# A change to a kernel

A Trainium2 kernel in raw Bass. Each change is traced through the code before it is run; then its result is given, and at the end why.

## The inputs

From the reference program:

~~~python
kernel_name = 'mk_recurrent_d1_jaxref_r8_5d26f3'
~~~

The reference program's inputs, by name, type and shape:

~~~text
L0_attn_input_states: float32 [1, 1024, 512]
L0_attn_in_proj_w: float32 [18560, 512]
L0_attn_conv_w: float32 [10240, 1, 4]
L0_attn_conv_b: float32 [10240]
L0_attn_dt_bias: float32 [128]
L0_attn_A_log: float32 [128]
L0_attn_D: float32 [128]
L0_attn_norm_w: float32 [8192]
L0_attn_out_w: float32 [512, 8192]
L0_ffn_W_base: float32 [512, 512]
L0_ffn_b_base: float32 [512]
L0_ffn_W_router: float32 [8, 512]
L0_ffn_A: float32 [8, 16, 512]
L0_ffn_B: float32 [8, 512, 16]
~~~

## The kernel

This version passes the check below. Parts that the changes do not touch are left out, as marked.

~~~python
from contextlib import ExitStack
import concourse.bass as bass
from concourse import mybir
ALU = mybir.AluOpType
ACT = mybir.ActivationFunctionType
F32 = mybir.dt.float32
F32R = mybir.dt.float32r
U32 = mybir.dt.uint32
AX = mybir.AxisListType
P = 128
L = 1024
HID = 512
KT = HID // P
H, HP, N, G, K = 128, 64, 128, 8, 4
INTER = H * HP
CS = 128
NC = L // CS
HALF = L // 2
CH = HALF // CS
GH = H // G
NP = INTER // G // P
NT = 2 + 2 * NP
AHEAD = 3
EPS = 1e-5
E_, R_ = 8, 16
# ... lines 26 to 32 stand in the diff
        def sem(name):
            return ctx.enter_context(nc.semaphore(name))
        ps = ctx.enter_context(nc.psum_tensor("pro_ps", [P, 8, 512], F32))
        xin = sb("xin", [P, NC, HID])
        ident, mhalf = c["ident"], c["mhalf"]
# ... lines 38 to 41 left out
        wdt, wdth, wdtl = sb("wdt", [P, KT * P]), sb("wdth", [P, KT * P], F32R), sb("wdtl", [P, KT * P], F32R)
        RA = E_ * R_ + E_
        wra, wrah, wral = sb("wra", [P, KT * RA]), sb("wrah", [P, KT * RA], F32R), sb("wral", [P, KT * RA], F32R)
        wb, wbh, wbl = sb("wb", [P, KT * HID]), sb("wbh", [P, KT * HID], F32R), sb("wbl", [P, KT * HID], F32R)
        bt = sb("bt", [P, HID])
        bb = sb("bb", [P, HID])
        hpar = sb("hpar", [P, 2])
        eA = sb("eA", [P, 1])
        reset = sb("reset", [P, L])
        v, u, w1, lnw, d1, e0, rr = (sb(n, [P, L]) for n in ("dv", "du", "dw", "dln", "dd", "de", "dr"))
        dt, cum = sb("dt", [P, L]), sb("cum", [P, L])
# ... lines 53 to 61 stand in the diff
        sm, rs = sb("sm", [P, NC]), sb("rsm", [P, NC])
        th = sb("fth", [P, 2, HID])
        ff = sb("ff", [P, NC, HID])
        pick = sb("pick", [P, GH])
        s_x = [sem(f"x_loaded{m}") for m in range(NC)]
        s_wd, s_wr, s_wb, s_par, s_bt = (sem(n) for n in ("wdt_in", "wra_in", "wb_in", "par_in", "bt_in"))
        s_const = sem("p_const")
        s_stat, s_ve, s_rstd, s_xn = sem("stat"), sem("ve_s"), sem("rstd_s"), sem("xn")
        s_hi, s_lo = sem("wsplit_hi"), sem("wsplit_lo")
        s_xh, s_xl = sem("xn_hi"), sem("xn_lo")
        s_fill = sem("p_fill")
        s_dv, s_da = sem("dt_dve"), sem("dt_act")
        s_T = sem("T_out")
# ... lines 75 to 90 stand in the diff
            sp.dma_start(xin[:, 0, :], d["x"][0]).then_inc(s_x[0], 16)
            sp.dma_start(wdt[:, :], d["wdt"]).then_inc(s_wd, 16)
            for m in range(1, NC):
                sp.dma_start(xin[:, m, :], d["x"][m]).then_inc(s_x[m], 16)
            sp.dma_start(hpar[:, :], d["hpar"]).then_inc(s_par, 16)
            sp.dma_start(wra[:, :], d["wra"]).then_inc(s_wr, 16)
            sp.dma_start(wb[:, :], d["wb"]).then_inc(s_wb, 16)
            sp.dma_start(bt[:, :], d["bt"]).then_inc(s_bt, 16)
            sp.dma_start(bb[:, :], d["bb"].broadcast_to([P, HID])).then_inc(s_bt, 16)
            for n in range(AHEAD):
                if n >= 2:
# ... lines 102 to 119 stand in the diff
            pool.wait_ge(s_const, 1)
            pool.affine_select(out=ident[:, :], in_=ident[:, :], compare_op=ALU.not_equal, fill=1.0, base=0,
                               pattern=[[-1, P]], channel_multiplier=1).then_inc(s_const, 1)
            pool.memset(mhalf[:, :], -0.5).then_inc(s_const, 1)
# ... lines 124 to 140 left out
            pool.memset(c["tri"][:, :], 1.0).then_inc(s_const, 1)
            pool.memset(c["ones"][:, :], 1.0).then_inc(s_const, 1)
            pool.tensor_tensor(pick[:, :], ident[:, 0:GH], ident[:, GH:2 * GH], ALU.add).then_inc(s_const, 1)
            pool.wait_ge(s_const, 16)
# ... lines 145 to 212 stand in the diff
                act.wait_ge(loaded, 16)
# ... lines 214 to 224 stand in the diff
            act.wait_ge(s_par, 16)
            act.activation(eA[:, :], hpar[:, 1:2], ACT.Exp).then_inc(s_da, 1)
# ... lines 227 to 256 stand in the diff
            def link(ins):
                chain[0] += 1
                ins.then_inc(s_dv, 1)
                dve.wait_ge(s_dv, chain[0])
            for b in range(2):
# ... lines 262 to 268 left out
                dve.tensor_scalar(ve[:, hb], mv[:, hb, 1], EPS, None, ALU.add).then_inc(s_ve, 1)
            for m in range(NC):
# ... lines 271 to 297 stand in the diff
            def route(ins):
                nr[0] += 1
                ins.then_inc(s_rt, 1)
# ... lines 301 to 307 stand in the diff
            route(dve.tensor_tensor(msk[:, :, :], experts, per_token(mif[:, :, 0:1]), ALU.is_equal))
            route(dve.tensor_tensor(tmp[:, :, :], experts, per_token(mif[:, :, 1:2]), ALU.is_equal))
# ... lines 310 to 312 left out
            route(dve.tensor_reduce(sm[:, :], ex[:, :, :], AX.X, ALU.add))
            route(dve.reciprocal(rs[:, :], sm[:, :]))
# ... lines 315 to 328 stand in the diff
            dve.wait_ge(s_stat, 2 * NC + 2)
            dve.scalar_tensor_tensor(dt[:, :], v[:, :], 0.0, rr[:, :], ALU.max, ALU.add).then_inc(s_stat, 1)
# ... lines 331 to 333 left out
            dve.wait_ge(s_const, 5)
            link(dve.tensor_tensor_scan(cum[:, :], reset[:, :], w1[:, :], 0.0, ALU.mult, ALU.add))
# ... lines 336 to 368 stand in the diff
        def two_types(name, shape):
            place = -(-nc.sbuf_base // 32) * 32
            plain = sb(name, shape)
            return plain, nc.alloc_sbuf_tensor_at(name + "_r", shape, F32R, offset=place)
        per, early = {}, {}
        def sem(name, per_group=0, before=0):
            s = ctx.enter_context(nc.semaphore(name))
            per[name], early[name] = per_group, before
# ... lines 377 to 384 stand in the diff
        sT = sb("sTg", [P, 3, NC, GH])
        cdec = sb("cdecg", [P, NC, GH])
        cg = sb("cg", [P, L], F32R)
        raw = sb("raw", [P, K - 1 + L])
        acc = sb("acc", [P, L])
        th = sb("th", [P, L])
        xc = sb("xc", [P, 2, L])
        zb, zb_r = two_types("zb", [P, 2, L])
        xdt = sb("xdt", [P, L])
# ... lines 394 to 400 stand in the diff
        y, y_r = two_types("y", [P, 2, HALF])
        sqb = sb("sqb", [P, 2, HALF])
        sqa = sb("sqa", [P, L])
        varS = sb("varS", [P, NC])
        rs = sb("rs", [P, NC])
        gT, gT_r = two_types("gT", [P, NP, L])
        ow, ow_r = two_types("ow", [P, NP, HID])
        oacc = sb("oacc", [P, NC, HID])
        gh = sb("gh", [P, NP * P], F32R)
        OW_ORDER = (2, 3, 4, 5, 6, 7, 0, 1)
        OW_POOL = 4
        cpar_in, cpar_half = sem("cpar_in", 16), sem("cpar_half", 1)
        cpar_b_in, cpar_b_half = sem("cpar_b_in", 16), sem("cpar_b_half", 1)
        wraw_in = [sem(f"wraw_in{i}", 16 * NT // 2, 16 * ((AHEAD + 1 - i) // 2)) for i in range(2)]
# ... lines 415 to 421 left out
        scores, s_out = sem("scores", 2), sem("scores_out", 2)
# ... lines 423 to 430 stand in the diff
        gated, squared, sq_added = sem("gated", 2 * NP), sem("squared", 2 * NP), sem("sq_added", 2 * NP)
# ... lines 432 to 435 left out
        const, const_dve = sem("const"), sem("const_dve")
# ... lines 437 to 439 left out
        def need(eng, event, g, k, back=0):
            s, name = event
            n = per[name]
            k -= back * n + early[name]
            if isinstance(g, int):
                if g * n + k > 0:
                    eng.wait_ge(s, g * n + k)
            elif n + k > 0:
                eng.wait_ge(s, g * n + k)
        def did(ins, event):
            ins.then_inc(event[0], 1)
        def sl(h):
            return slice(h * HALF, (h + 1) * HALF)
        def bank(b):
# ... lines 454 to 460 stand in the diff
        def ow_low(p):
            return ow_r[:, p, :]
        def g_high(m):
            if m % 4 == 0:
                return gh[:, :]
            if m % 4 == 1:
                return sc_r[:, :]
# ... lines 468 to 486 stand in the diff
                sp.dma_start(cdec[:, :, :], d["cdec"][:, bass.ds(g * GH, GH)].unsqueeze(0)
                             .broadcast_to([P, NC, GH])).then_inc(sc_in[0], 16)
                for s in range(2):
                    sp.dma_start(cg[s * GH:(s + 1) * GH, :].bitcast(F32), d["hl"][s, bass.ds(g * GH, GH), :])\
                        .then_inc(sc_in[0], 16)
                sp.dma_start(dn[:, :, :], d["dn"][g]).then_inc(dn_in[0], 16)
                load_w(g, 5)
                need(sp, conv, g, 3)
                sp.dma_start(cpar_b[:, :], d["cpar_b"][g + 1]).then_inc(cpar_b_in[0], 16)
                need(sp, out_made, g, 0)
                sp.dma_start(ow[:, :, :], d["owt"][g]).then_inc(ow_in[0], 16)
# ... lines 498 to 507 stand in the diff
                    need(sp, x_turned, G, 0)
                if m >= 2:
                    sp.wait_ge(fin_add[0], m - 1)
                sp.dma_start(xc[:, 0, sl(m % 2)], d["g2"][m]).then_inc(fin_in[m % 2][0], 16)
# ... lines 512 to 516 left out
            sp.dma_start(d["out"][NC - 1], th[:, sl((NC - 1) % 2)]).then_inc(fin_st[(NC - 1) % 2][0], 16)
            for i in range(2):
                sp.wait_ge(fin_st[i][0], 16 * NC // 2)
# ... lines 520 to 526 stand in the diff
                need(pool, w_hi, g, n + 1)
                did(pool.tensor_tensor(wl[:, n % 3, :], wraw[:, n % 2, :], wh[:, n % 3, :], ALU.subtract), w_lo)
# ... lines 529 to 558 left out
            def group(g, first):
                if not first:
                    gate(g, NP - 1, 1, 1)
                if not first:
                    add_sq(g, NP - 1, 0, 1)
                    add_sq(g, NP - 1, 1, 1)
                low(g, 3)
                low(g, 4)
                if not first:
                    norm(g, 1)
                low(g, 5)
                need(pool, sc_in, g, 64)
                for p in range(NP):
                    xdl_(g, p, 0)
                    if p:
                        gate(g, p - 1, 1)
                    if 6 + 2 * p < NT + AHEAD:
                        low(g, 6 + 2 * p)
                    xdl_(g, p, 1)
                    if p:
                        add_sq(g, p - 1, 0)
                        add_sq(g, p - 1, 1)
                    if 7 + 2 * p < NT + AHEAD:
                        low(g, 7 + 2 * p)
                    if p == NP - 1:
                        low_out(g, 0)
                        low_out(g, 1)
                    gate(g, p, 0)
                for i in range(2, OW_POOL):
                    low_out(g, i)
# ... lines 589 to 602 left out
        def _(pe):
            def project(g, n, h):
# ... lines 605 to 612 left out
                for k in range(KT):
                    for wt, xt in split_terms(wh, wl, xnh, xnl):
                        mm = pe.matmul(bank(h), wt[:, n % 3, k * P:(k + 1) * P], xt[:, k, sl(h)],
                                       start=i == 0, stop=i == 3 * KT - 1)
                        i += 1
# ... lines 618 to 624 stand in the diff
            def output(g, m, back):
# ... lines 626 to 654 left out
            def turn_x(g, p, h):
# ... lines 656 to 660 left out
                for c in range(CH):
# ... lines 662 to 678 stand in the diff
                    need(pe, s_out, g, 2)
# ... lines 680 to 686 left out
            def intra(g, p, h, back=0):
# ... lines 688 to 692 left out
                for c in range(CH):
                    for a in range(2):
                        mm = pe.matmul(bank(6)[a * HP:(a + 1) * HP, chunk(c)],
# ... lines 696 to 698 left out
            def inter(g, p, h, back=0):
# ... lines 700 to 708 stand in the diff
# ... lines 709 to 731 left out
                for p in range(NP):
# ... lines 733 to 735 left out
                    if p:
                        intra(g, p - 1, 1)
# ... lines 738 to 744 stand in the diff
                    spread_(g, p, 1, 1)
# ... lines 746 to 752 stand in the diff
# ... lines 753 to 764 left out
        def _(act):
# ... lines 766 to 777 left out
            def tanh(g, t):
                need(act, conv, g, 3 * t + 3)
                did(act.activation(th[:, :], acc[:, :], ACT.Tanh), tanh_x)
            def tanh_gate(g, p, h):
                need(act, projected, g, 2 * (3 + 2 * p) + h + 1)
# ... lines 783 to 800 stand in the diff
                did(act.activation(sqb[:, h, :], gT[:, p, sl(h)], ACT.Square), squared)
# ... lines 802 to 830 left out
            def group(g, first):
# ... lines 832 to 862 left out
                for p in range(NP):
                    more = p + 1 < NP
                    if 6 + 2 * p < NT + AHEAD:
# ... lines 866 to 872 stand in the diff
# ... lines 873 to 878 left out
# ... lines 879 to 885 stand in the diff
# ... lines 886 to 899 left out
        def _(dve):
# ... lines 901 to 944 left out
            def carry(g, p, h):
# ... lines 946 to 948 left out
# ... lines 949 to 961 stand in the diff
                        n += 1
            def decayed_scores(g, p, h, a):
                need(dve, decay, g, 4 * p + 2 * h + a + 1)
# ... lines 965 to 979 stand in the diff
                did(dve.tensor_tensor(ow_low(p), ow[:, p, :], ow_high(p), ALU.subtract), ow_lo_dve)
# ... lines 981 to 997 left out
            def group(g, first):
# ... lines 999 to 1033 left out
                for p in range(NP):
# ... lines 1035 to 1048 left out
                    if more:
                        silu(g, 3 + p)
                        silu_gate(g, p + 1, 0)
# ... lines 1052 to 1058 stand in the diff
            low_g(G, 0, 1)
# ... lines 1060 to 1073 left out
def build(nc, d):
    d["hl"] = nc.dram_tensor("cum_parts", (2, H, L), F32).ap()
    d["sT"] = nc.dram_tensor("token_scalars", (G, P, 3 * NC * GH), F32).ap()
    d["cdec"] = nc.dram_tensor("chunk_decays", (NC, H), F32).ap()
    d["g2"] = nc.dram_tensor("ffn_factor", (NC, P, HID), F32).ap()
    with ExitStack() as ctx:
        xnh = ctx.enter_context(nc.sbuf_tensor("xnT_hi", [P, KT, L], F32R))
        xnl = ctx.enter_context(nc.sbuf_tensor("xnT_lo", [P, KT, L], F32R))
        def sb(name, shape, dt=F32):
            return ctx.enter_context(nc.sbuf_tensor(name, shape, dt))
        w = sb("wraw", [P, 2, KT * P]), sb("wh", [P, 3, KT * P], F32R), sb("wl", [P, 3, KT * P], F32R)
        c = {"ident": sb("ident", [P, P]),
# ... lines 1086 to 1095 stand in the diff
        return w.reshape(-1, P, KT, P).transpose(0, 3, 2, 1)
# ... lines 1097 to 1103 left out
    gt, xt, bt, ct = (tiles(t) for t in (gate, xs, b, c))
    pairs = np.stack([xt.reshape(G, NP, P, KT, P), gt.reshape(G, NP, P, KT, P)], 2).reshape(G, 2 * NP, P, KT, P)
    wt = np.concatenate([bt[:, None], ct[:, None], pairs], 1).reshape(G * NT, P, KT * P)
    wt = np.concatenate([wt, np.zeros((AHEAD, P, KT * P), w.dtype)])
# ... lines 1108 to 1114 left out
    dn = np.stack([dcol, a["L0_attn_norm_w"].reshape(G, NP, P)], 1).transpose(0, 3, 1, 2)
# ... lines 1116 to 1137 left out
~~~

## The check

Each version is built for the chip and then run in the instruction-level simulator with its race detector on. The run must end, and the outputs must be finite and agree with the reference within bounds. A version can fail by a data race, a semaphore race, a deadlock, NaN or inf, wrong values, a read of memory that it has not written, or a refusal by the build. The simulator fills memory that was never written with NaN and refuses most reads of bytes that still belong to an earlier tile. The race detector takes semaphore waits and drains, with what follows from them, as order. Queue order serves between TensorE's matmuls and transposes, except in the row-tile case below; on another engine it does not order a compute instruction's write after an earlier compute instruction's read, whatever the distance. It also counts as data races, when nothing orders them, two engines on one PSUM bank and 32-partition quadrant, reads included; two matmuls from different row tiles of one tiling mode into one bank and quadrant; and two Pool instructions in which different Q7 cores both read or both write the same 16 partitions, the cores being counted from each operand's start partition. A wait on an engine's compute instruction covers its earlier compute instructions. Most reads of SBUF or PSUM bytes last written under another tensor's name are refused, padding included.

## Change 1, to the kernel above

~~~diff
--- before.py
+++ after.py
@@ -26,7 +26,7 @@
 LORA_SCALE = 2.0
 def split_terms(hi, lo, xhi, xlo):
     return ((hi, xhi), (hi, xlo), (lo, xhi))
-def prologue(nc, d, xnh, xnl, c, w):
+def prologue(nc, d, xnh, xnl, c, w, stored):
     with ExitStack() as ctx:
         def sb(name, shape, dt=F32):
             return ctx.enter_context(nc.sbuf_tensor(name, shape, dt))
@@ -53,9 +53,10 @@
         chi, clo = sb("chi", [P, L], F32R), sb("clo", [P, L], F32R)
         cdec = sb("cdecp", [P, NC])
         sT = sb("sT", [P, G, 3, NC, GH])
+        hr = sb("hr", [P, NC, RA])
         hs = sb("hs", [P, NC, E_ * R_])
         hwT = sb("hwT", [P, L])
-        lg, mx, ex, msk, tmp = (sb(n, [P, NC, E_]) for n in ("lg", "mx", "ex", "msk", "tmp8"))
+        mx, ex, msk, tmp = (sb(n, [P, NC, E_]) for n in ("mx", "ex", "msk", "tmp8"))
         mi = sb("mi", [P, NC, E_], U32)
         mif = sb("mif", [P, NC, E_])
         iot = sb("iot", [P, E_])
@@ -75,16 +76,27 @@
         s_ra, s_rt, s_rx = sem("ra_out"), sem("route"), sem("route_exp")
         s_hw = sem("hwT_out")
         s_ff, s_th, s_f2 = sem("ff_sum"), sem("ff_tanh"), sem("ff_done")
-        s_st = sem("p_store")
         s_base = sem("ffn_base")
         s_aw, s_ah, s_al = [sem("ahead_in0"), sem("ahead_in1")], sem("ahead_hi"), sem("ahead_lo")
         block = ctx.enter_context(nc.Block())
-        FX, FD, FR, FF, FT, FH, FL = 0, 8, 10, 18, 26, 32, 34
-        def bank(f):
-            return ps[:, f % 8, :]
+        order = ([("x", m, m) for m in range(NC)]
+                 + [("dt", h, h) for h in range(2)]
+                 + [("router", m, (m + 2) % 8) for m in range(NC)]
+                 + [("base", m, m + 2) for m in range(6)]
+                 + [("hT", f, f) for f in range(2)]
+                 + [("ffn", m, m + 2) for m in range(6)]
+                 + [("T", 0, 0), ("T", 1, 1)]
+                 + [("base", 6, 2), ("ffn", 6, 2), ("T", 2, 0), ("T", 3, 1)]
+                 + [("base", 7, 3), ("ffn", 7, 3), ("T", 4, 0), ("T", 5, 1)])
+        number = {(kind, i): n for n, (kind, i, _) in enumerate(order)}
+        bank_of = {(kind, i): b for kind, i, b in order}
+        def bank(kind, i):
+            return ps[:, bank_of[kind, i], :]
+        def made(eng, kind, i):
+            eng.wait_ge(s_fill, number[kind, i] + 1)
         def lo_part(dve, m):
             dve.wait_ge(s_xh, m + 1)
-            dve.tensor_tensor(xnl[:, :, m * P:(m + 1) * P], bank(FX + m).rearrange("p (k t) -> p k t", k=KT),
+            dve.tensor_tensor(xnl[:, :, m * P:(m + 1) * P], bank("x", m).rearrange("p (k t) -> p k t", k=KT),
                               xnh[:, :, m * P:(m + 1) * P], ALU.subtract).then_inc(s_xl, 1)
         @block.sync
         def _(sp):
@@ -102,18 +114,17 @@
                     sp.wait_ge(s_al, n - 1)
                 sp.dma_start(w[0][:, n % 2, :], d["wt"][n]).then_inc(s_aw[n % 2], 16)
             sp.wait_ge(s_da, 4)
-            sp.dma_start(d["hl"][0], chi[:, :].bitcast(F32)).then_inc(s_st, 16)
+            sp.dma_start(d["hl"][0], chi[:, :].bitcast(F32)).then_inc(stored, 16)
             sp.wait_ge(s_dv, 14)
-            sp.dma_start(d["hl"][1], clo[:, :].bitcast(F32)).then_inc(s_st, 16)
+            sp.dma_start(d["hl"][1], clo[:, :].bitcast(F32)).then_inc(stored, 16)
             sp.wait_ge(s_da, 6)
-            sp.dma_start(d["cdec"].rearrange("c h -> h c"), cdec[:, :], allow_slow_non_contiguous=True).then_inc(s_st, 16)
+            sp.dma_start(d["cdec"].rearrange("c h -> h c"), cdec[:, :], allow_slow_non_contiguous=True).then_inc(stored, 16)
             sp.wait_ge(s_T, 6)
             sp.dma_start(d["sT"].rearrange("g p a -> p g a"),
-                         sT[:, :, :, :, :].rearrange("p g a c h -> p g (a c h)")).then_inc(s_st, 16)
+                         sT[:, :, :, :, :].rearrange("p g a c h -> p g (a c h)")).then_inc(stored, 16)
             for m in range(NC):
                 sp.wait_ge(s_f2, m + 1)
-                sp.dma_start(d["g2"][m], ff[:, m, :]).then_inc(s_st, 16)
-            sp.wait_ge(s_st, 16 * (4 + NC))
+                sp.dma_start(d["g2"][m], ff[:, m, :]).then_inc(stored, 16)
         @block.gpsimd
         def _(pool):
             pool.memset(ident[:, :], 0.0).then_inc(s_const, 1)
@@ -145,68 +156,69 @@
             pool.affine_select(out=c["tri"][:, :], in_=c["tri"][:, :], compare_op=ALU.is_ge, fill=0.0, base=0,
                                pattern=[[1, P]], channel_multiplier=-1).then_inc(s_const, 1)
             pool.tensor_copy(c["one_head"][:, :], pick[:, :]).then_inc(s_const, 1)
-            pool.tensor_copy(c["two_heads"][:, :, :].rearrange("p n (a q) -> p (n a) q", a=2),
-                             pick[:, :].unsqueeze(2).broadcast_to([P, GH, HP])).then_inc(s_const, 1)
         @block.tensor
         def _(pe):
-            pe.wait_ge(s_const, 2)
-            for m in range(NC):
+            def three(out, terms):
+                for i, (wt, xt) in enumerate(terms):
+                    mm = pe.matmul(out, wt, xt, start=i == 0, stop=i == 3 * KT - 1)
+                return mm
+            def turn(out, srcs):
+                for c, src in enumerate(srcs):
+                    mm = pe.transpose(out[:, c * P:(c + 1) * P], src, ident[:, :])
+                return mm
+            def x_(m):
+                if m == 0:
+                    pe.wait_ge(s_const, 2)
                 pe.wait_ge(s_xn, m + 1)
-                for k in range(KT):
-                    mm = pe.transpose(bank(FX + m)[:, k * P:(k + 1) * P], xin[:, m, k * P:(k + 1) * P], ident[:, :])
-                mm.then_inc(s_fill, 1)
-            pe.wait_ge(s_lo, 1)
-            pe.wait_ge(s_xl, NC)
-            for h in range(2):
-                i = 0
-                for k in range(KT):
-                    for wt, xt in split_terms(wdth, wdtl, xnh, xnl):
-                        mm = pe.matmul(bank(FD + h), wt[:, k * P:(k + 1) * P], xt[:, k, h * HALF:(h + 1) * HALF],
-                                       start=i == 0, stop=i == 3 * KT - 1)
-                        i += 1
-                mm.then_inc(s_fill, 1)
-            pe.wait_ge(s_lo, 2)
-            for m in range(NC):
+                return turn(bank("x", m), [xin[:, m, k * P:(k + 1) * P] for k in range(KT)])
+            def dt_(h):
+                if h == 0:
+                    pe.wait_ge(s_lo, 1)
+                    pe.wait_ge(s_xl, NC)
+                return three(bank("dt", h), [(wt[:, k * P:(k + 1) * P], xt[:, k, h * HALF:(h + 1) * HALF])
+                                             for k in range(KT) for wt, xt in split_terms(wdth, wdtl, xnh, xnl)])
+            def router_(m):
+                if m == 0:
+                    pe.wait_ge(s_lo, 2)
                 if m == 6:
                     pe.wait_ge(s_dv, 4)
-                i = 0
-                for k in range(KT):
-                    for wt, xt in split_terms(wrah, wral, xnh, xnl):
-                        mm = pe.matmul(bank(FR + m)[:, 0:RA], xt[:, k, m * P:(m + 1) * P],
-                                       wt[:, k * RA:(k + 1) * RA], start=i == 0, stop=i == 3 * KT - 1)
-                        i += 1
-                mm.then_inc(s_fill, 1)
-            pe.wait_ge(s_lo, 3)
-            for m in range(NC):
-                pe.wait_ge(s_ra, 2 * (m + 1))
-                i = 0
-                for k in range(KT):
-                    for wt, xt in split_terms(wbh, wbl, xnh, xnl):
-                        mm = pe.matmul(bank(FF + m), xt[:, k, m * P:(m + 1) * P], wt[:, k * HID:(k + 1) * HID],
-                                       start=i == 0, stop=i == 3 * KT - 1)
-                        i += 1
-                mm.then_inc(s_fill, 1)
-            pe.wait_ge(s_dv, 16)
-            pe.wait_ge(s_da, 5)
-            for f in range(6):
-                src = (rr, dt, d1)[f // 2]
-                pe.wait_ge(s_base, f + 1)
-                for c in range(CH):
-                    cc = (f % 2) * CH + c
-                    mm = pe.transpose(bank(FT + f)[:, c * P:(c + 1) * P], src[:, cc * P:(cc + 1) * P], ident[:, :])
-                mm.then_inc(s_fill, 1)
-            pe.wait_ge(s_rt, 11 + 2 * NC)
-            for f in range(2):
-                pe.wait_ge(s_base, 6 + f + 1)
-                for c in range(CH):
-                    mm = pe.transpose(bank(FH + f)[:, c * P:(c + 1) * P], hs[:, f * CH + c, :], ident[:, :])
-                mm.then_inc(s_fill, 1)
-            pe.wait_ge(s_T, 6)
-            pe.wait_ge(s_hw, 2)
-            pe.wait_ge(s_bt, 32)
-            for m in range(NC):
-                pe.matmul(bank(FL + m), hwT[:, m * P:(m + 1) * P], bt[:, :], start=True, stop=True)\
-                    .then_inc(s_fill, 1)
+                return three(bank("router", m)[:, 0:RA], [(xt[:, k, m * P:(m + 1) * P], wt[:, k * RA:(k + 1) * RA])
+                                                          for k in range(KT)
+                                                          for wt, xt in split_terms(wrah, wral, xnh, xnl)])
+            def base_(m):
+                if m == 0:
+                    pe.wait_ge(s_lo, 3)
+                if m < 6:
+                    pe.wait_ge(s_ra, m + 1)
+                else:
+                    pe.wait_ge(s_ff, m - 5)
+                for i, (k, wt, xt) in enumerate((k, wt, xt) for k in range(KT)
+                                                for wt, xt in split_terms(wbh, wbl, xnh, xnl)):
+                    mm = pe.matmul(bank("base", m), xt[:, k, m * P:(m + 1) * P], wt[:, k * HID:(k + 1) * HID],
+                                   start=i == 0, stop=False)
+                return mm
+            def hT_(f):
+                if f == 0:
+                    pe.wait_ge(s_rt, 10 + 2 * NC)
+                    pe.wait_ge(s_ra, NC)
+                return turn(bank("hT", f), [hs[:, f * CH + c, :] for c in range(CH)])
+            def ffn_(m):
+                if m == 0:
+                    pe.wait_ge(s_hw, 2)
+                    pe.wait_ge(s_bt, 32)
+                return pe.matmul(bank("ffn", m), hwT[:, m * P:(m + 1) * P], bt[:, :], start=False, stop=True)
+            def T_(f):
+                if f == 0:
+                    pe.wait_ge(s_dv, 16)
+                    pe.wait_ge(s_da, 5)
+                    pe.wait_ge(s_hw, 2)
+                if f >= 2:
+                    pe.wait_ge(s_T, f - 1)
+                return turn(bank("T", f), [(cum, dt, d1)[f // 2][:, cc * P:(cc + 1) * P]
+                                           for cc in range((f % 2) * CH, (f % 2 + 1) * CH)])
+            steps = {"x": x_, "dt": dt_, "router": router_, "base": base_, "hT": hT_, "ffn": ffn_, "T": T_}
+            for kind, i, _ in order:
+                steps[kind](i).then_inc(s_fill, 1)
         @block.scalar
         def _(act):
             def hi(n, dst, src, loaded):
@@ -214,11 +226,16 @@
                 act.copy(dst[:, :], src[:, :]).then_inc(s_hi, 1)
             hi(0, wdth, wdt, s_wd)
             for m in range(NC):
-                act.wait_ge(s_fill, m + 1)
+                made(act, "x", m)
                 act.copy(xnh[:, :, m * P:(m + 1) * P],
-                         bank(FX + m).rearrange("p (k t) -> p k t", k=KT)).then_inc(s_xh, 1)
+                         bank("x", m).rearrange("p (k t) -> p k t", k=KT)).then_inc(s_xh, 1)
             hi(1, wrah, wra, s_wr)
             hi(2, wbh, wb, s_wb)
+            def tanh(m):
+                act.wait_ge(s_ff, m + 1)
+                if m >= 2:
+                    act.wait_ge(s_f2, m - 1)
+                act.activation(th[:, m % 2, :], ff[:, m, :], ACT.Tanh, scale=0.5).then_inc(s_th, 1)
             def ahead(n):
                 act.wait_ge(s_aw[n % 2], 16 * (n // 2 + 1))
                 act.copy(w[1][:, n, :], w[0][:, n % 2, :]).then_inc(s_ah, 1)
@@ -227,30 +244,26 @@
             act.wait_ge(s_dv, 4)
             act.activation(u[:, :], u[:, :], ACT.Exp, scale=-1.0).then_inc(s_da, 1)
             for m in range(NC):
-                act.wait_ge(s_fill, FR + m + 1)
-                act.wait_ge(s_ra, 2 * m + 1)
-                act.copy(hs[:, m, :], bank(FR + m)[:, 0:E_ * R_]).then_inc(s_ra, 1)
+                made(act, "router", m)
+                act.copy(hr[:, m, :], bank("router", m)[:, 0:RA]).then_inc(s_ra, 1)
                 if m == 3:
                     act.wait_ge(s_dv, 5)
                     act.activation(lnw[:, :], w1[:, :], ACT.Ln).then_inc(s_da, 1)
             act.wait_ge(s_rt, 2 * NC + 1)
             act.activation(ex[:, :, :], ex[:, :, :], ACT.Exp).then_inc(s_rx, 1)
+            for n in range(AHEAD):
+                ahead(n)
+            for f in range(2):
+                made(act, "hT", f)
+                act.copy(hwT[:, f * HALF:(f + 1) * HALF], bank("hT", f)).then_inc(s_hw, 1)
             act.wait_ge(s_dv, 13)
             act.copy(chi[:, :], cum[:, :]).then_inc(s_da, 1)
-            act.wait_ge(s_dv, 17)
+            act.wait_ge(s_dv, 16)
             act.activation(d1[:, :], d1[:, :], ACT.Exp).then_inc(s_da, 1)
             act.activation(cdec[:, :], cum[:, :].rearrange("p (c t) -> p c t", t=CS)[:, :, CS - 1], ACT.Exp)\
                 .then_inc(s_da, 1)
-            for f in range(2):
-                act.wait_ge(s_fill, FH + f + 1)
-                act.copy(hwT[:, f * HALF:(f + 1) * HALF], bank(FH + f)).then_inc(s_hw, 1)
-            for n in range(AHEAD):
-                ahead(n)
             for m in range(NC):
-                act.wait_ge(s_ff, m + 1)
-                if m >= 2:
-                    act.wait_ge(s_f2, m - 1)
-                act.activation(th[:, m % 2, :], ff[:, m, :], ACT.Tanh, scale=0.5).then_inc(s_th, 1)
+                tanh(m)
         @block.vector
         def _(dve):
             chain = [0]
@@ -271,27 +284,26 @@
                 dve.wait_ge(s_rstd, 1 + 2 * m // NC)
                 dve.tensor_scalar(xin[:, m, :], xin[:, m, :], mv[:, m, 0:1], rstd[:, m:m + 1],
                                   ALU.subtract, ALU.mult).then_inc(s_xn, 1)
-                if m:
-                    lo_part(dve, m - 1)
-            lo_part(dve, NC - 1)
+            for m in range(NC):
+                lo_part(dve, m)
             dve.wait_ge(s_par, 16)
             for h in range(2):
                 sl = slice(h * HALF, (h + 1) * HALF)
-                dve.wait_ge(s_fill, FD + h + 1)
-                link(dve.tensor_scalar(v[:, sl], bank(FD + h), hpar[:, 0:1], None, ALU.add))
+                made(dve, "dt", h)
+                link(dve.tensor_scalar(v[:, sl], bank("dt", h), hpar[:, 0:1], None, ALU.add))
                 link(dve.scalar_tensor_tensor(u[:, sl], v[:, sl], -1.0, v[:, sl], ALU.mult, ALU.max))
             dve.wait_ge(s_da, 2)
             link(dve.tensor_scalar(w1[:, :], u[:, :], 1.0, None, ALU.add))
             link(dve.tensor_scalar(d1[:, :], w1[:, :], 1.0, None, ALU.subtract))
             link(dve.tensor_scalar(e0[:, :], d1[:, :], 0.0, None, ALU.is_equal))
+            link(dve.tensor_tensor(d1[:, :], d1[:, :], e0[:, :], ALU.add))
+            link(dve.reciprocal(rr[:, :], d1[:, :]))
+            lg = hr[:, :, E_ * R_:RA]
             for m in range(NC):
-                dve.wait_ge(s_fill, FR + m + 1)
-                if m:
-                    dve.wait_ge(s_ra, 2 * m)
-                dve.tensor_copy(lg[:, m, :], bank(FR + m)[:, E_ * R_:RA]).then_inc(s_ra, 1)
-                dve.wait_ge(s_ra, 2 * m + 1)
+                dve.wait_ge(s_ra, m + 1)
                 dve.max(mx[:, m, :], lg[:, m, :]).then_inc(s_rt, 1)
-                dve.wait_ge(s_rt, 2 * m + 1)
+            for m in range(NC):
+                dve.wait_ge(s_rt, m + 1)
                 dve.max_index(mi[:, m, :], mx[:, m, :], lg[:, m, :]).then_inc(s_rt, 1)
             dve.wait_ge(s_rt, 2 * NC)
             nr = [2 * NC]
@@ -301,7 +313,7 @@
                 dve.wait_ge(s_rt, nr[0])
             def per_token(x):
                 return x.broadcast_to([P, NC, E_])
-            route(dve.tensor_tensor(ex[:, :, :], lg[:, :, :], per_token(mx[:, :, 0:1]), ALU.subtract))
+            route(dve.tensor_tensor(ex[:, :, :], lg, per_token(mx[:, :, 0:1]), ALU.subtract))
             route(dve.tensor_copy(mif[:, :, :], mi[:, :, :]))
             dve.wait_ge(s_const, 13)
             experts = iot[:, :].unsqueeze(1).broadcast_to([P, NC, E_])
@@ -315,14 +327,13 @@
             route(dve.tensor_scalar(rs[:, :], rs[:, :], LORA_SCALE, None, ALU.mult))
             route(dve.tensor_tensor(ex[:, :, :], ex[:, :, :],
                                     rs[:, :].unsqueeze(2).broadcast_to([P, NC, E_]), ALU.mult))
-            dve.wait_ge(s_ra, 2 * NC)
-            hv = hs[:, :, :].rearrange("p m (e r) -> p (m e) r", r=R_)
-            route(dve.tensor_tensor(hv, hv, ex[:, :, :].rearrange("p m e -> p (m e)").unsqueeze(2)
-                                    .broadcast_to([P, NC * E_, R_]), ALU.mult))
+            for m in range(NC):
+                i = dve.tensor_tensor(hs[:, m, :].rearrange("p (e r) -> p e r", r=R_),
+                                      hr[:, m, 0:E_ * R_].rearrange("p (e r) -> p e r", r=R_),
+                                      ex[:, m, :].unsqueeze(2).broadcast_to([P, E_, R_]), ALU.mult)
+            route(i)
             dve.wait_ge(s_da, 3)
             link(dve.tensor_tensor(lnw[:, :], lnw[:, :], e0[:, :], ALU.add))
-            link(dve.tensor_tensor(d1[:, :], d1[:, :], e0[:, :], ALU.add))
-            link(dve.reciprocal(rr[:, :], d1[:, :]))
             dve.tensor_tensor(lnw[:, :], lnw[:, :], u[:, :], ALU.mult).then_inc(s_stat, 1)
             dve.wait_ge(s_stat, 2 * NC + 1)
             dve.tensor_tensor(rr[:, :], rr[:, :], lnw[:, :], ALU.mult).then_inc(s_stat, 1)
@@ -336,33 +347,37 @@
             dve.wait_ge(s_da, 4)
             link(dve.tensor_tensor(clo[:, :], cum[:, :], chi[:, :], ALU.subtract))
             link(dve.tensor_tensor(cum[:, :], chi[:, :], clo[:, :], ALU.add))
-            link(dve.tensor_copy(rr[:, :], cum[:, :]))
             cc = cum[:, :].rearrange("p (c t) -> p c t", t=CS)
             link(dve.tensor_tensor(d1[:, :].rearrange("p (c t) -> p c t", t=CS),
                                    cc[:, :, CS - 1:CS].broadcast_to([P, NC, CS]), cc, ALU.subtract))
-            for m in range(NC):
-                dve.wait_ge(s_fill, FF + m + 1)
-                if m == 0:
-                    dve.wait_ge(s_bt, 32)
-                dve.tensor_tensor(ff[:, m, :], bank(FF + m), bb[:, :], ALU.add).then_inc(s_base, 1)
-            for f in range(6):
-                dve.wait_ge(s_fill, FT + f + 1)
+            def take_T(f):
+                made(dve, "T", f)
                 q, c0 = f // 2, (f % 2) * CH
                 for c in range(CH):
                     i = dve.tensor_copy(sT[:, :, q, c0 + c, :],
-                                        bank(FT + f)[:, c * P:(c + 1) * P].rearrange("p (g h) -> p g h", h=GH))
+                                        bank("T", f)[:, c * P:(c + 1) * P].rearrange("p (g h) -> p g h", h=GH))
                 i.then_inc(s_T, 1)
+            def take_ffn(m):
+                made(dve, "ffn", m)
+                dve.tensor_tensor(ff[:, m, :], bank("ffn", m), bb[:, :], ALU.add).then_inc(s_ff, 1)
             def factor(m):
                 dve.wait_ge(s_th, m + 1)
                 dve.scalar_tensor_tensor(ff[:, m, :], th[:, m % 2, :], 1.0, ff[:, m, :],
                                          ALU.add, ALU.mult).then_inc(s_f2, 1)
-            for m in range(NC):
-                dve.wait_ge(s_fill, FL + m + 1)
-                dve.tensor_tensor(ff[:, m, :], bank(FL + m), ff[:, m, :], ALU.add).then_inc(s_ff, 1)
+            dve.wait_ge(s_bt, 32)
+            for m in range(6):
+                take_ffn(m)
                 if m:
                     factor(m - 1)
+            for m in range(6, NC):
+                take_T(2 * m - 12)
+                take_T(2 * m - 11)
+                take_ffn(m)
+                factor(m - 1)
+            take_T(4)
+            take_T(5)
             factor(NC - 1)
-def mixer(nc, d, xnh, xnl, c, w):
+def mixer(nc, d, xnh, xnl, c, w, stored):
     with ExitStack() as ctx:
         def sb(name, shape, dt=F32):
             return ctx.enter_context(nc.sbuf_tensor(name, shape, dt))
@@ -377,8 +392,7 @@
             return s, name
         ps = ctx.enter_context(nc.psum_tensor("ps", [P, 8, 512], F32))
         wraw, wh, wl = w
-        ident, tri, ones, mhalf, one_head, two_heads = (
-            c[n] for n in ("ident", "tri", "ones", "mhalf", "one_head", "two_heads"))
+        ident, tri, ones, mhalf, one_head = (c[n] for n in ("ident", "tri", "ones", "mhalf", "one_head"))
         cpar_b = sb("cpar_b", [P, K + 1])
         cpar = sb("cpar", [P, NP + 1, K + 1])
         dn = sb("dn", [P, 2, NP])
@@ -394,7 +408,7 @@
         ct = sb("ct", [P, L])
         btok, btok_r = two_types("btok", [P, L])
         xdl, xdl_r = two_types("xdl", [P, L])
-        prev = sb("prev", [P, NC, P])
+        prev = sb("prev", [P, NC - 1, P])
         lm, lm_r = two_types("lm", [P, 4, HALF])
         sc, sc_r = two_types("sc", [P, L])
         e2, e2_r = two_types("e2", [P, 2, HALF])
@@ -423,8 +437,8 @@
         b_turned, b_out = sem("b_turned", 2), sem("b_out", 2)
         x_turned, xdt_done, xdl_done = sem("x_turned", 2 * NP), sem("xdt_done", 2 * NP), sem("xdl_done", 2 * NP)
         chunk_states, state_step = sem("chunk_states", 2 * NP), sem("state_step", 13 * NP)
-        spread, lag = sem("spread", 6 * NP), sem("lag", 4 * NP)
-        decay, e_done = sem("decay", 4 * NP), sem("e_done", 2 * NP)
+        spread, lag = sem("spread", 4 * NP), sem("lag", 4 * NP)
+        decay, e_done = sem("decay", 4 * NP), sem("e_done", 4 * NP)
         m_done = sem("m_done", 4 * NP)
         y_intra, y_inter = sem("y_intra", 2 * NP), sem("y_inter", 2 * NP)
         inter_scaled, y_sum, y_done = sem("inter_scaled", 2 * NP), sem("y_sum", 2 * NP), sem("y_done", 2 * NP)
@@ -454,7 +468,6 @@
             return ps[:, b, :]
         def chunk(c):
             return slice(c * CS, (c + 1) * CS)
-        SPREAD = {(0, 0): 0, (0, 1): 1, (0, "E"): 2, (1, 0): 3, (1, 1): 4, (1, "E"): 5}
         OUT_BANKS = (2, 3, 6, 7)
         def ow_high(p):
             return lm_r[:, p, :] if p < 2 else (zb_r[:, 0, sl(p % 2)], xdl_r[:, sl(p % 2)], btok_r[:, sl(p % 2)])[p // 2 - 1]
@@ -468,19 +481,22 @@
             return (e2_r if m % 4 == 2 else y_r)[:, :, :].rearrange("p h t -> p (h t)")
         def g_low(p, m):
             return gT_r[:, p, chunk(m)]
-        def spread_bank(p, h, a):
-            return 4 + (6 * p + SPREAD[h, a]) % 2
+        def spread_bank(a):
+            return 4 + a
         block = ctx.enter_context(nc.Block())
         @block.sync
         def _(sp):
             def load_w(g, n):
                 need(sp, w_lo, g, n - 1)
                 sp.dma_start(wraw[:, n % 2, :], d["wt"][g * NT + n]).then_inc(wraw_in[n % 2][0], 16)
-            def group(g):
+            def group(g, first):
                 need(sp, conv, g, 0)
                 sp.dma_start(cpar[:, :, :], d["cpar"][g]).then_inc(cpar_in[0], 16)
                 load_w(g, 3)
                 load_w(g, 4)
+                if first:
+                    sp.wait_ge(const[0], 3)
+                    sp.wait_ge(stored, 16 * (4 + NC))
                 need(sp, y_done, g, 0)
                 sp.dma_start(sT[:, :, :, :], d["sT"][g].rearrange("p (a c h) -> p a c h", a=3, c=NC))\
                     .then_inc(sc_in[0], 16)
@@ -498,10 +514,9 @@
                 for n in range(6, NT + AHEAD):
                     load_w(g, n)
             sp.dma_start(cpar_b[:, :], d["cpar_b"][0]).then_inc(cpar_b_in[0], 16)
-            sp.wait_ge(const[0], 4)
-            group(0)
+            group(0, True)
             with sp.Fori(1, G) as g:
-                group(g)
+                group(g, False)
             for m in range(NC):
                 if m == 0:
                     need(sp, y_done, G, 0)
@@ -520,7 +535,6 @@
         @block.gpsimd
         def _(pool):
             pool.memset(raw[:, 0:K - 1], 0.0).then_inc(const[0], 1)
-            pool.memset(prev[:, 0, :], 0.0).then_inc(const[0], 1)
             pool.memset(cg[:, :].bitcast(F32), 0.0).then_inc(const[0], 1)
             pool.memset(oacc[:, :, :], 0.0).then_inc(const[0], 1)
             def low(g, n):
@@ -618,7 +632,7 @@
                 did(mm, projected)
             def variance(g, back):
                 need(pe, sq_added, g, 2 * NP, back)
-                need(pe, lag, g, 4 * NP, back)
+                need(pe, e_done, g, 4 * NP, back)
                 for m in range(NC):
                     mm = pe.matmul(bank(4)[:, m:m + 1], sqa[:, chunk(m)], ones[:, :], start=True, stop=True)
                 did(mm, var_made)
@@ -662,17 +676,12 @@
                     mm = pe.transpose(bank(2)[:, chunk(c)], xc[:, p % 2, chunk(h * CH + c)], ident[:, :])
                 did(mm, x_turned)
             def spread_(g, p, h, a):
-                k = SPREAD[h, a]
-                event, n = ((lag, 4 * p), (e_done, 2 * p), (lag, 4 * p + 1), (lag, 4 * p + 2),
-                            (e_done, 2 * p + 1), (lag, 4 * p + 3))[k]
-                need(pe, event, g, n)
-                if p == 0 and k == 0:
+                need(pe, e_done, g, 4 * p + 2 * h + a - 1)
+                if (p, h, a) == (0, 0, 0):
                     need(pe, var_out, g, 0)
                     need(pe, sc_in, g, 64)
-                sel = two_heads[:, p, :] if a == "E" else \
-                    one_head[:, 2 * p + a:2 * p + a + 1].broadcast_to([P, P])
-                out = bank(spread_bank(p, h, a))
-                did(pe.matmul(out, sel, cg[:, sl(h)], start=True, stop=True), spread)
+                did(pe.matmul(bank(spread_bank(a)), one_head[:, 2 * p + a:2 * p + a + 1].broadcast_to([P, P]),
+                              cg[:, sl(h)], start=True, stop=True), spread)
             def states(g, p, h):
                 need(pe, xdl_done, g, 2 * p + h + 1)
                 if (p, h) == (0, 0):
@@ -700,9 +709,9 @@
                 need(pe, state_step, g, 13 * p + (13 if h else 5), back)
                 if (p, h) != (0, 0):
                     need(pe, inter_scaled, g, 2 * p + h, back)
-                for c in range(CH):
+                for c in range(0 if h else 1, CH):
                     cc = h * CH + c
-                    mm = pe.matmul(bank(7)[:, chunk(c)], prev[:, cc, :], ct[:, chunk(cc)], start=True, stop=True)
+                    mm = pe.matmul(bank(7)[:, chunk(c)], prev[:, cc - 1, :], ct[:, chunk(cc)], start=True, stop=True)
                 did(mm, y_inter)
             def group(g, first):
                 if first:
@@ -738,7 +747,6 @@
                         inter(g, p - 1, 1)
                     turn_x(g, p, 0)
                     project(g, 4 + 2 * p, 0)
-                    spread_(g, p, 0, "E")
                     spread_(g, p, 1, 0)
                     turn_x(g, p, 1)
                     states(g, p, 0)
@@ -746,7 +754,6 @@
                     project(g, 4 + 2 * p, 1)
                     states(g, p, 1)
                     intra(g, p, 0)
-                    spread_(g, p, 1, "E")
                     if more:
                         project(g, 5 + 2 * p, 0)
                     inter(g, p, 0)
@@ -783,18 +790,18 @@
                 need(act, gated, g, 2 * p + h - 3)
                 did(act.activation(zb[:, p % 2, sl(h)], bank(h), ACT.Tanh, scale=0.5), tanh_z)
             def decays(g, p, h, a):
-                need(act, spread, g, 6 * p + SPREAD[h, a] + 1)
+                need(act, spread, g, 4 * p + 2 * h + a + 1)
                 need(act, y_intra, g, 2 * p + h - 1)
+                cum = bank(spread_bank(a))
                 for c in range(CH):
-                    i = act.activation(lm[:, 2 * h + a, chunk(c)], bank(spread_bank(p, h, a))[:, chunk(c)], ACT.Relu,
+                    i = act.activation(lm[:, 2 * h + a, chunk(c)], cum[:, chunk(c)], ACT.Relu,
                                        bias=sT[:, 0, h * CH + c, 2 * p + a:2 * p + a + 1], scale=-1.0)
                 did(i, lag)
+                need(act, inter_scaled, g, 2 * p + h - 1)
+                rows = slice(a * HP, (a + 1) * HP)
+                did(act.activation(e2[rows, h, :], cum[rows, :], ACT.Exp), e_done)
                 need(act, lag, g, 4 * p + 2 * h + a + 1)
                 did(act.activation(lm[:, 2 * h + a, :], lm[:, 2 * h + a, :], ACT.Exp, scale=-1.0), decay)
-            def decay_rows(g, p, h):
-                need(act, spread, g, 6 * p + SPREAD[h, "E"] + 1)
-                need(act, inter_scaled, g, 2 * p + h - 1)
-                did(act.activation(e2[:, h, :], bank(spread_bank(p, h, "E")), ACT.Exp), e_done)
             def square(g, p, h, back=0):
                 need(act, gated, g, 2 * p + h + 1, back)
                 need(act, sq_added, g, 2 * p + h - 1, back)
@@ -866,7 +873,6 @@
                         high(g, 6 + 2 * p)
                     decays(g, p, 0, 0)
                     decays(g, p, 0, 1)
-                    decay_rows(g, p, 0)
                     decays(g, p, 1, 0)
                     if p:
                         square(g, p - 1, 0)
@@ -879,7 +885,6 @@
                     take(g, 3 + p, 4 + 2 * p, 1)
                     if 7 + 2 * p < NT + AHEAD:
                         high(g, 7 + 2 * p)
-                    decay_rows(g, p, 1)
                     scale_out(g, p)
                     if more:
                         tanh(g, 3 + p)
@@ -949,13 +954,13 @@
                 for c in range(CH - h):
                     cc = h * CH + c
                     if cc == 0:
-                        did(dve.tensor_copy(prev[:, 1, :], bank(3)[:, chunk(0)]), state_step)
+                        did(dve.tensor_copy(prev[:, 0, :], bank(3)[:, chunk(0)]), state_step)
                         n += 1
                         continue
                     need(dve, state_step, g, n)
                     for a in range(2):
                         w = slice(a * HP, (a + 1) * HP)
-                        did(dve.scalar_tensor_tensor(prev[:, cc + 1, w], prev[:, cc, w],
+                        did(dve.scalar_tensor_tensor(prev[:, cc, w], prev[:, cc - 1, w],
                                                      cdec[:, cc, 2 * p + a:2 * p + a + 1],
                                                      bank(3)[:, c * CS + a * HP:c * CS + (a + 1) * HP],
                                                      ALU.mult, ALU.add), state_step)
@@ -965,15 +970,19 @@
                 did(dve.tensor_tensor(lm[:, 2 * h + a, :], lm[:, 2 * h + a, :], sc[:, sl(h)], ALU.mult), m_done)
             def combine(g, p, h, back=0):
                 need(dve, y_inter, g, 2 * p + h + 1, back)
-                need(dve, e_done, g, 2 * p + h + 1, back)
+                need(dve, e_done, g, 4 * p + 2 * h + 2, back)
                 need(dve, gated, g, 2 * p + h - 1, back)
-                did(dve.tensor_tensor(y[:, h, :], bank(7), e2[:, h, :], ALU.mult), inter_scaled)
+                old = slice(0 if h else CS, HALF)
+                did(dve.tensor_tensor(y[:, h, old], bank(7)[:, old], e2[:, h, old], ALU.mult), inter_scaled)
+                need(dve, y_intra, g, 2 * p + h + 1, back)
+                if h == 0:
+                    dve.scalar_tensor_tensor(y[:, h, 0:CS], xc[:, p % 2, 0:CS], dn[:, 0, p:p + 1], bank(6)[:, 0:CS],
+                                             ALU.mult, ALU.add)
                 need(dve, inter_scaled, g, 2 * p + h + 1, back)
-                need(dve, y_intra, g, 2 * p + h + 1, back)
-                did(dve.tensor_tensor(y[:, h, :], bank(6), y[:, h, :], ALU.add), y_sum)
+                did(dve.tensor_tensor(y[:, h, old], bank(6)[:, old], y[:, h, old], ALU.add), y_sum)
                 need(dve, y_sum, g, 2 * p + h + 1, back)
-                did(dve.scalar_tensor_tensor(y[:, h, :], xc[:, p % 2, sl(h)], dn[:, 0, p:p + 1], y[:, h, :],
-                                             ALU.mult, ALU.add), y_done)
+                did(dve.scalar_tensor_tensor(y[:, h, old], xc[:, p % 2, h * HALF + old.start:(h + 1) * HALF],
+                                             dn[:, 0, p:p + 1], y[:, h, old], ALU.mult, ALU.add), y_done)
             def low_out(g, i):
                 p = OW_ORDER[i]
                 need(dve, ow_hi, g, i + 1)
@@ -1052,7 +1061,7 @@
                         silu_gate(g, p + 1, 1)
                 for i in range(OW_POOL, NP):
                     low_out(g, i)
-            dve.wait_ge(const[0], 4)
+            dve.wait_ge(const[0], 3)
             group(0, True)
             with dve.Fori(1, G) as g:
                 group(g, False)
@@ -1086,10 +1095,10 @@
              "tri": sb("tri", [P, P]),
              "ones": sb("ones", [P, 1]),
              "mhalf": sb("mhalf", [P, NC]),
-             "one_head": sb("one_head", [P, GH], F32R),
-             "two_heads": sb("two_heads", [P, NP, P], F32R)}
-        prologue(nc, d, xnh, xnl, c, w)
-        mixer(nc, d, xnh, xnl, c, w)
+             "one_head": sb("one_head", [P, GH], F32R)}
+        stored = ctx.enter_context(nc.semaphore("scratch_stored"))
+        prologue(nc, d, xnh, xnl, c, w, stored)
+        mixer(nc, d, xnh, xnl, c, w, stored)
 def lay_out(a):
     import numpy as np
     def tiles(w):
~~~

### Trace

1. Hunks in order.
 - `prologue` takes `stored`; `hr` [P,NC,136] is new and `lg` becomes a view of it.
 - PSUM: the FX..FL numbers become an `order` list with banks and `made`; `base` and `ffn` now accumulate in one bank.
 - Sync: stores increment `stored`; the closing `sp.wait_ge(s_st, ...)` is removed.
 - Pool: `two_heads` removed. PE: steps rewritten, hT wait `11 + 2 * NC` becomes `10 + 2 * NC`.
 - ACT: one copy to `hr` per router tile; `ahead` and hwT copies moved earlier; `s_dv` 17 becomes 16.
 - DVE: max and max_index in two loops; `d1`, `rr` links earlier; hs multiply as eight ops; `rr` copy removed; take_T/take_ffn interleaved.
 - Mixer: `prev` has 7 slots and no memset; const total is 3; the first group waits on `stored`; spread "E" removed, decay rows come from banks 4+a; `inter` and `combine` skip chunk 0.

2. PSUM banks. x0..x7 use 0..7. dt uses 0,1 after `s_xl` 8. router m uses (m+2)%8: router 0 in bank 2, router 5 in 7, routers 6,7 in 0,1 after `s_dv` 4, when both dt halves are in `v`. base m (m<6) in bank m+2 waits `s_ra` m+1, the copy of router m. hT waits `s_ra` 8. base 6 returns to bank 2 after `s_ff` 1, base 7 to bank 3 after `s_ff` 2. T f>=2 reuses bank f%2 after `s_T` f-1, so T2 waits 1 and T5 waits 4. Each reuse has its wait.

3. Does splitting base and ffn lose the sum? base starts with `start=i == 0` and `stop=False`; ffn m uses `start=False` in the same bank. Between them only hT writes, in banks 0 and 1. By the Trainium skill's page on PSUM, `first_mm` clears only its own bank's bits, so ffn adds to base. This closes.

4. Deadlock in the tail? PE runs T0, T1, base6, ffn6, T2, T3, base7, ffn7, T4, T5. DVE takes ffn 0..5, T0, T1, ffn6, T2, T3, ffn7, T4, T5. T2 needs `s_T` 1, given at T0; base6 needs `s_ff` 1, given long before. factor(4) needs tanh(4), which needs `s_ff` 5 and `s_f2` 3. No cycle.

5. `s_dv`: 4 for v/u, w1 5, d1 6, e0 7, d1+e0 8, rr 9, lnw 10. The total before the scan equals the old one, since two links only moved earlier. ACT still uses 13 for cum; clo 14, cum 15; without the rr copy, d1 is 16, matching the new waits in ACT and `T_`.

6. Routing count on `s_rt`: max gives 8, max_index 8, so 16, and `nr = [2 * NC]`. Route calls printed: ex subtract (17), mif copy (18), two is_equal (19, 20), then lines 310-312 left out, then reduce, reciprocal, `LORA_SCALE`, ex multiply, and the hs multiply. That is nine printed calls. Was the old PE wait, 11+16=27, reachable? The passing version met it, so lines 310-312 hold at least two route calls (for two, the hs multiply is number 27). The change removes one route call (`hv`) and adds one, `route(i)`, leaving the count unchanged. So `route(i)` is at least 27.

7. Does PE cover hs before reading it? `hT_` waits `pe.wait_ge(s_rt, 10 + 2 * NC)`, that is 26, and `pe.wait_ge(s_ra, NC)`. With two unseen calls, 26 is `route(dve.tensor_tensor(ex[:, :, :], ex[:, :, :], rs...))`. The eight ops that write `hs[:, m, :]` come after it; only the last increments, to 27. `s_ra` 8 is ACT's copy into `hr`, which no longer fills `hs`. Does another PE wait cover it? base m waits `s_ra`, not DVE's later work; `s_hw` and `s_dv` 16 waits come after hT in `order`. So the transpose of `hs[:, 0, :]` is not ordered after the write. If more calls are hidden, the wait is even further short. Timing may let DVE finish first, since PE has 72 base matmuls beforehand, but no order exists.

8. Stores left open at the end of the prologue. Which mixer tensors lie on `ff`? Prologue offsets from the shared base: xin 16384, a few hundred unseen bytes, weights 6144+6528+24576, bt/bb 4096, reset 4096, seven 28672, dt/cum 8192, chi/clo 8192, sT 12288, hr 4352, hs and hwT 8192, small ones about 1.6 KB, th 4096: `ff` runs from about 137.9K to 154.2K. Mixer: through `rs` about 83.8K, gT to 116.6K, ow to 133.0K, so `oacc` is 133.0K to 149.4K. The ranges overlap if the space is reused, and both sets together would not fit otherwise.

9. Who orders them? Pool runs memsets of raw, cg, and `pool.memset(oacc[:, :, :], 0.0)` with no wait on `stored`; only Sync's first group waits `16 * (4 + NC)`. A DMA still reading `ff` is not completed by Sync having issued it; the Trainium skill's DMA page makes the completion semaphore the ordering. Whether Block exit would wait for DMAs is not printed. This is a second, likely unordered access.

10. DRAM reads of sT, cdec, hl and g2 in the mixer follow `stored` 192 on Sync; those close.

11. Mixer spread: `spread_` for index k=4p+2h+a needs `e_done` k-1, so bank 4+a was last read by index k-2 and is free. ACT issues e2's Exp after Relu on the same bank, so `e_done` covers both. `variance` needs `e_done` 4NP before bank 4.

12. `prev`: chunk 0 writes slot 0, chunk cc writes slot cc from cc-1, last cc=6; `inter` reads cc-1 for cc=1..7. `combine` for h=0 writes y[:,0,0:128] separately after `y_intra`; its unsignalled op precedes `y_done` on DVE, whose wait covers it. No unwritten read.

13. Weighing: the hs read in step 7 is unordered on every schedule and comes in the prologue; step 9 comes later and leans on the Block's exit. Finite values may well result from the timing, so the forecast is a data race between the DVE write of `hs` and its PE transpose.

Verdict before the run: it fails with a data race (chance of passing: 4 in 100).

### Result

The version failed with a data race.

~~~text
RaceCondition: Single-core race (core 0)
READ(hs) without proper synchronization with prior op WRITE(hs) which is DVE instruction #70, but this READ is only synchronized with DVE instructions through #69.
Prior Instruction I-690 : DVE TensorTensor wait:S[route]>=26 out=[dt.float32@hs_set:[[1024, 128], [1, 128]]] in=[dt.float32@hr_set:[[1088, 128], [1, 128]], dt.float32@ex_set:[[64, 128], [1, 8], [0, 16]]] op=AluOpType.mult 
Current Instruction I-383 :  PE Matmult wait:S[ra_out]>=8 out=[dt.float32@pro_ps_set:[[4096, 128], [1, 128]]] in=[dt.float32@ident_set:[[128, 128], [1, 128]], dt.float32@hs_set:[[1024, 128], [1, 128]]] start_tensor_calc=True stop_tensor_calc=True is_transpose=True tile_size=(128, 128) tile_position=(0, 0) 
~~~

## Trying a fix

Step 7 found it: Pe's `s_ra` 8 transpose I-383 reads `hs` after `s_rt` 26, DVE #69; #70, I-690, is the first multiply, and `route(i)` signals 27. `hT_` needs 11 + 2 * NC. Step 9's likely slip, `oacc` over `ff`, needs Pool to wait for `stored`.

~~~diff
--- before.py
+++ after.py
@@ -200,5 +200,5 @@
             def hT_(f):
                 if f == 0:
-                    pe.wait_ge(s_rt, 10 + 2 * NC)
+                    pe.wait_ge(s_rt, 11 + 2 * NC)
                     pe.wait_ge(s_ra, NC)
                 return turn(bank("hT", f), [hs[:, f * CH + c, :] for c in range(CH)])
@@ -537,4 +537,5 @@
             pool.memset(raw[:, 0:K - 1], 0.0).then_inc(const[0], 1)
             pool.memset(cg[:, :].bitcast(F32), 0.0).then_inc(const[0], 1)
+            pool.wait_ge(stored, 16 * (4 + NC))
             pool.memset(oacc[:, :, :], 0.0).then_inc(const[0], 1)
             def low(g, n):
~~~

Count 27 is signalled by the last of the eight multiplies, so it covers all of `hs`; DVE reaches it without needing `hT`. All twelve stores depend only on the prologue, so Pool's wait for 192 ends, and DVE inherits it through `const` 3. No space is added. The remaining risk is a hidden fault in the mixer, where `e2` is now written earlier in each pair and the left-out waits decide about its other readers. Chance of passing: 77 in 100.

The patched version passed the check.

The run bears out the count of 27: the race on `hs` is gone, and no further fault shows. The patched version was not run on a chip. The first hunk cures the race. Pool's wait for `stored` rests on left-out allocations and an unprinted Block exit, and no run tested it alone. It gives up the overlap of the `oacc` memset, and of DVE's mixer work behind `const` 3, with the stores.

## Why change 1 failed

The deciding rule is the check's, and the Trainium skill's architecture page agrees: engines run in parallel and synchronise only through semaphores, and unsynchronised access is a real hazard. Before the change PE's wait for `11 + 2 * NC` covered the single `hv` multiply. A chip could read stale `hs`: the 72 base matmuls queued ahead of the transposes may hide it in time, but order nothing (not run).

The trace in hindsight. The trace's forecast was right, and by the real cause: steps 6 and 7 decided it. Only their exact numbers needed lines 310-312, left out, to hold just two route calls; with more, PE's wait would fall further short. The message's wait for 26 on the first multiply settles the number.

Step 3 is false in "Between them only hT writes, in banks 0 and 1": between base 0 and ffn 0, base 1 to 5 also write, in banks 3 to 7. Its conclusion holds, since groups that are open together lie in different banks.

Step 8 estimated left-out bytes, and step 9 rested on an unprinted Block exit. The runs leave that second fault open: the first stopped at `hs`, and the patched version already has Pool's wait for `stored`.

To carry over. When a change replaces a counted instruction by several with one increment on the last, or edits the consumer's wait, recount which increment that wait reaches, and check that it comes with or after the last write of the bytes that the consumer reads.
